# A change to a kernel

A Trainium2 kernel in raw Bass. Each change is traced through the code before it is run; then its result is given, and at the end why.

## The inputs

From the reference program:

~~~python
kernel_name = 'mk_adj_ffn_d2_adj_r2_4f2064'
~~~

The reference program's inputs, by name, type and shape:

~~~text
x: float32 [2048, 512]
adj: float32 [2048, 2048]
L0_gnn_W_seq: float32 [512, 512]
L0_gnn_a1: float32 [32]
L0_gnn_a2: float32 [32]
L0_gnn_W_out: float32 [512, 512]
L0_gnn_b_out: float32 [512]
L0_ffn_gate_w: float32 [512, 8]
L0_ffn_w_gate: float32 [8, 512, 384]
L0_ffn_w_up: float32 [8, 512, 384]
L0_ffn_w_down: float32 [8, 384, 512]
L1_ffn_Wr: float32 [512, 8]
L1_ffn_br: float32 [8]
L1_ffn_W1: float32 [8, 512, 2048]
L1_ffn_b1: float32 [8, 2048]
L1_ffn_W2: float32 [8, 2048, 512]
L1_ffn_b2: float32 [8, 512]
~~~

## The kernel

This version passes the check below. Parts that the changes do not touch are left out, as marked.

~~~python
from contextlib import ExitStack
import concourse.bass as bass
from concourse import mybir
F32 = mybir.dt.float32
F32R = mybir.dt.float32r
BF16 = mybir.dt.bfloat16
FP8 = mybir.dt.float8e4
U32 = mybir.dt.uint32
I32 = mybir.dt.int32
ALU = mybir.AluOpType
ACT = mybir.ActivationFunctionType
AX = mybir.AxisListType
RMAX = bass.bass_isa.ReduceOp.max
P = 128
N = 2048
D = 512
NT = N // P
KD = D // P
H = 16
DH = D // H
C1 = DH + 1
E = 8
TOPK = 2
I0 = 384
KI = I0 // P
BR = 256
NB0 = N * TOPK // BR + E - 1
HID = 2048
CAP = N * TOPK // E
CT = CAP // P
WC = D + 2 * H
EPS = 1e-5
SLOPE = 0.2
BIG = 1e30
TIE = 64.0
FAR = 1.0e6
SENT = 16 * NT * TOPK
START = 3
def rounds(eng, total, period, step, tail=2, head=0):
# ... lines 40 to 50 left out
GROUPS = [slice(0, 2), slice(2, 4)] + FOURS[1:]
GROUP_OF = [g for g, tiles in enumerate(GROUPS) for _ in range(tiles.start, tiles.stop)]
def members(tiles):
    return range(tiles.start, tiles.stop)
class Chain:
    def __init__(self, eng, sem, passed=None):
        self.eng, self.sem, self.n, self.off, self.passed = eng, sem, 0, 0, passed
    def link(self, ins):
        self.n += 1
        ins.then_inc(self.sem, 1)
        self.hold()
    def hold(self):
        self.eng.wait_ge(self.sem, self.off + self.n)
        if self.passed is not None:
            self.eng.sem_inc(self.passed, 1)
    def loop(self, i, per_round):
        self.off = i * per_round
# ... lines 68 to 72 left out
class Ctx:
    def __init__(self, nc, stack, tag):
        self.nc, self.stack, self.tag = nc, stack, tag
    def sb(self, name, shape, dt=F32):
        return self.stack.enter_context(self.nc.sbuf_tensor(f"{self.tag}_{name}", shape, dt))
    def ps(self, name, shape, dt=F32):
        return self.stack.enter_context(self.nc.psum_tensor(f"{self.tag}_{name}", shape, dt))
    def sem(self, name):
        s = self.nc.alloc_semaphore(f"{self.tag}_{name}")
        SPENT.append(s)
        return s
# ... lines 84 to 110 left out
def newton_rsqrt(ch, out, root, value, t):
    ch.link(ch.eng.reciprocal(out, root))
    ch.link(ch.eng.tensor_tensor(t, out, out, ALU.mult))
    ch.link(ch.eng.tensor_tensor(t, t, value, ALU.mult))
    ch.link(ch.eng.tensor_scalar(t, t, -0.5, 1.5, ALU.mult, ALU.add))
    ch.link(ch.eng.tensor_tensor(out, out, t, ALU.mult))
def norm_stats(nc, tag, bn, mean, rstd):
    with ExitStack() as st:
        c = Ctx(nc, st, tag)
        mv = c.sb("mv", [P, NT, 2])
        var = c.sb("var", [P, NT])
        root = c.sb("root", [P, NT])
        t = c.sb("t", [P, NT])
        ch_s, var_ready, root_ready = c.sem("chain"), c.sem("var_ready"), c.sem("root_ready")
        with nc.Block() as block:
            @block.vector
            def _(dve):
                ch = Chain(dve, ch_s)
                for n in range(NT):
                    dve.bn_aggr(mv[:, n, :], bn[:, n, :]).then_inc(ch_s, 1)
                ch.n = NT
                dve.wait_ge(ch_s, NT)
                ch.link(dve.tensor_copy(mean[:], mv[:, :, 0]))
                dve.tensor_scalar(var[:], mv[:, :, 1], EPS, None, ALU.add).then_inc(var_ready, 1)
                dve.wait_ge(root_ready, 1)
                newton_rsqrt(ch, rstd[:], root[:], var[:], t[:])
            @block.scalar
            def _(act):
                act.wait_ge(var_ready, 1)
                act.activation(root[:], var[:], ACT.Sqrt).then_inc(root_ready, 1)
# ... lines 141 to 145 left out
        mm = pe.matmul(out, al, bh, start=False, stop=(j == n - 1))
# ... lines 147 to 149 left out
    def put(item, then=()):
# ... lines 151 to 170 left out
        a_spare, prod, s1T, xn = spare[:, 0:N], spare[:, N:2 * N], spare[0:H, 2 * N:3 * N], spare[:, 3 * N:3 * N + 2 * D]
# ... lines 172 to 180 left out
        var, root, tmp = (c.sb(n, [P, NT]) for n in ("var", "root", "tmp"))
        mv = c.sb("mv", [P, NT, 2])
        diag = prod[:, 0:2 * P].bitcast(BF16).rearrange("p (t n) -> p t n", n=P)
        dif, pos = (prod[:, n * NT * H:(n + 1) * NT * H].rearrange("p (t h) -> p t h", h=H) for n in (1, 2))
# ... lines 185 to 187 left out
        xT = [c.ps(f"xT{u}", [P, KD, P]) for u in range(2)]
# ... lines 189 to 192 left out
        loaded = [c.sem(f"loaded{r}") for r in range(3)]
        cast, turned, evacuated = (c.sem(n) for n in ("cast", "turned", "evacuated"))
        varied, rooted, normed, x_turned, high, low = (
            c.sem(n) for n in ("varied", "rooted", "normed", "x_turned", "high", "low"))
        summed, copied, scored, misc_set, maxed, posed = (
            c.sem(n) for n in ("summed", "copied", "scored", "misc_set", "maxed", "posed"))
# ... lines 199 to 202 left out
        done.cast, done.turned, done.evacuated, done.summed, done.copied, done.scored = cast, turned, evacuated, summed, copied, scored
# ... lines 204 to 291 left out
            def high_part(p):
                act.wait_ge(x_turned, p + 1)
                if p >= 2:
                    act.wait_ge(summed, 2 * p - 2)
                act.copy(hi[p % 2][:], xT[p % 2][:]).then_inc(high, 1)
# ... lines 297 to 361 left out
            def low_part(p):
                dve.wait_ge(high, p + 1)
                dve.tensor_tensor(lo[p % 2][:], xT[p % 2][:], hi[p % 2][:], ALU.subtract).then_inc(low, 1)
# ... lines 365 to 436 left out
            def turn(p):
                pe.wait_ge(normed, p + 1)
                if p >= 2:
                    pe.wait_ge(low, p - 1)
                for j in range(KD):
                    mm = pe.transpose(xT[p % 2][:, j, :], xn[:, (p % 2) * D + j * P:(p % 2) * D + (j + 1) * P], k.ident[:])
                mm.then_inc(x_turned, 1)
# ... lines 444 to 488 left out
    high = upper(vals)
# ... lines 490 to 498 left out
def attention(nc, k, adj8, mask, s1_row, vals, seq, ea, eb, g, ns2, big_s2, s1_rows, tables, tags, total, rows_in, spilled, done,
              x, x_next, x_in, W_out, w_next, w_in):
    HB = NT // 2
    HW = N // 2
# ... lines 503 to 506 left out
        return sum(len(at) for at in COMPARED[:h]) + sum(j <= last for j in COMPARED[h])
# ... lines 508 to 512 left out
        h, last = f // len(SPLIT), 4 * SPLIT[f % len(SPLIT)] + 3
# ... lines 514 to 524 left out
        high = upper(vals)
        sums = c.sb("sums", [P, HB, 2 * C1])
        num = c.sb("num", [P, HB, C1])
        acc = [c.ps(f"acc{u}", [P, HB, 256]) for u in range(2)]
# ... lines 529 to 693 left out
        def _(sp):
            for sync, _, _, _, _ in stages:
                sync(sp)
        @block.gpsimd
        def _(pool):
            for _, gpsimd, _, _, _ in stages:
                gpsimd(pool)
        @block.scalar
        def _(act):
            for _, _, scalar, _, _ in stages:
                scalar(act)
        @block.vector
        def _(dve):
            for _, _, _, vector, _ in stages:
                vector(dve)
        @block.tensor
        def _(pe):
            for _, _, _, _, tensor in stages:
                tensor(pe)
# ... lines 713 to 716 left out
    k.ident = c.sb("ident", [P, P])
    k.identb = c.sb("identb", [P, P], BF16)
    k.before = c.sb("before", [P, P], BF16)
    k.ones = c.sb("ones", [P, P], BF16)
    k.zerob = c.sb("zerob", [P, P], BF16)
    k.zeros = c.sb("zeros", [P, D])
    k.expert_id = c.sb("expert_id", [P, E])
# ... lines 724 to 732 left out
        bias = c.sb("bias", [P, D])
# ... lines 734 to 740 left out
        xT = [c.ps(f"xT{u}", [P, KD, P]) for u in range(2)]
        out = [c.ps(f"out{u}", [P, D]) for u in range(2)]
        loaded, w_split, w_high = c.sem("loaded"), c.sem("w_split"), c.sem("w_high")
        iso_ready, counted, columns, corrected = (c.sem(n) for n in ("iso_ready", "counted", "columns", "corrected"))
# ... lines 745 to 747 left out
        turned, high, low, summed = c.sem("turned"), c.sem("high"), c.sem("low"), c.sem("summed")
        staged, biased, negated, exped, added = c.sem("staged"), c.sem("biased"), c.sem("negated"), c.sem("exped"), c.sem("added")
        with nc.Block() as block:
            @block.sync
            def _(sp):
                sp.dma_start(bias[:], b_out.rearrange("(a d) -> a d", a=1).to_broadcast([P, D])).then_inc(loaded, 16)
# ... lines 754 to 774 left out
                def high_part(t, u):
                    act.wait_ge(turned, START + t + 1)
                    act.wait_ge(summed, START + t - 1)
                    act.copy(hi[u][:], xT[u][:]).then_inc(high, 1)
# ... lines 779 to 800 left out
                def low_part(t, u):
                    dve.wait_ge(high, t + 1)
                    dve.tensor_tensor(lo[u][:], xT[u][:], hi[u][:], ALU.subtract).then_inc(low, 1)
# ... lines 804 to 842 left out
                def turn(t, u):
                    pe.wait_ge(staged, t + 1)
                    for j in range(KD):
                        mm = pe.transpose(xT[u][:, j, :], tile[:, u, j * P:(j + 1) * P], k.ident[:])
                    mm.then_inc(turned, 1)
# ... lines 848 to 859 left out
def route(nc, k, tag, x_sb, mean, rstd, W_r, b_r, xn, put_at, get_from, weight, block_expert, table=None, spill=None, tag_of=None):
    capped = block_expert is None
    NG = len(GROUPS)
    G = max(g.stop - g.start for g in GROUPS)
# ... lines 864 to 866 left out
        bias = c.sb("bias", [P, E])
        xT = [c.sb(f"xT{u}", [P, KD, G, P]) for u in range(2)]
        lgT = c.sb("lgT", [E, NT, P])
        logits = c.sb("logits", [P, NT, E])
        best = c.sb("best", [P, NT, 8])
        best_id = c.sb("best_id", [P, NT, 8], U32)
        chosen = c.sb("chosen", [P, NT, TOPK])
        hot = [c.sb(f"hot{q}", [P, NT, E]) for q in range(TOPK)]
        sel = c.sb("sel", [P, NT, E], BF16)
        gap = c.sb("gap", [P, NT])
        tail = c.sb("tail", [P, NT])
        before_tile = c.sb("before_tile", [P, NT + 1, E])
        pos = c.sb("pos", [P, NT, E])
        keep = c.sb("keep", [P, NT, E])
# ... lines 881 to 886 left out
        slot = c.sb("slot", [P, TOPK, NT])
        kept = c.sb("kept", [P, TOPK, NT])
        far = c.sb("far", [P, TOPK, NT])
        xT_ps = [c.ps(f"xT_ps{u}", [P, KD, P]) for u in range(2)]
        lgT_ps = [c.ps(f"lgT_ps{u}", [E, G, P]) for u in range(2)]
        lg_ps = c.ps("lg_ps", [P, NT, E])
        rank_ps = c.ps("rank_ps", [P, NT, E])
        total_ps = c.ps("total_ps", [P, NT, E])
        loaded, stored, normed, turned, copied, scored, score_kept, backed = (
            c.sem(x) for x in ("loaded", "stored", "normed", "turned", "copied", "scored", "score_kept", "backed"))
        chosen_s, ranked, placed, put, gapped, exped, ch_s = (
            c.sem(x) for x in ("chosen", "ranked", "placed", "put", "gapped", "exped", "chain"))
# ... lines 899 to 902 left out
            def _(sp):
                sp.dma_start(w[:], W_r.rearrange("(k p) e -> p k e", p=P)).then_inc(loaded, 16)
                if b_r is not None:
                    sp.dma_start(bias[:], b_r.rearrange("(a d) -> a d", a=1).to_broadcast([P, E])).then_inc(loaded, 16)
                if spill is not None:
                    for q in range(4):
                        sp.dma_start(spill[512 * q:512 * q + 512, :].rearrange("(t p) d -> p t d", p=P),
                                     x_sb[:, 4 * q:4 * q + 4, :]).then_inc(stored, 16)
                    sp.wait_ge(stored, 64)
            if capped:
                @block.gpsimd
                def _(pool):
                    for q in range(TOPK):
                        pool.iota(tag_of[:, q, :, 0], pattern=[[P, NT]], base=0, channel_multiplier=1,
                                  allow_small_or_imprecise_dtypes=True).then_inc(token_set, 1)
                    for g in range(NG):
                        pool.wait_ge(placed, g + 1)
                        dispatch(pool, xn, put_at, table, put, members(GROUPS[g]))
                    pool.wait_ge(token_set, TOPK)
                    pool.wait_ge(tagged, 1)
                    pool.wait_ge(put, SENT)
            @block.scalar
            def _(act):
                def keep_scores(g):
                    act.wait_ge(scored, g + 1)
                    act.copy(lgT[:, GROUPS[g], :], lgT_ps[g % 2][:, 0:len(members(GROUPS[g])), :]).then_inc(score_kept, 1)
# ... lines 929 to 941 left out
                def turn(g):
                    for n in members(GROUPS[g]):
                        pe.wait_ge(normed, n + 1)
                        if n >= 2:
                            pe.wait_ge(copied, n - 1)
                        for j in range(KD):
                            mm = pe.transpose(xT_ps[n % 2][:, j, :], xn[:, n, j * P:(j + 1) * P], k.ident[:])
                        mm.then_inc(turned, 1)
                def score(g):
                    pe.wait_ge(copied, GROUPS[g].stop)
                    if g >= 2:
                        pe.wait_ge(score_kept, g - 1)
                    for j in range(KD):
                        mm = pe.matmul(lgT_ps[g % 2][:, 0:len(members(GROUPS[g])), :], w[:, j, :], xT[g % 2][:, j, 0:len(members(GROUPS[g])), :], start=(j == 0), stop=(j == KD - 1))
                    mm.then_inc(scored, 1)
                def rank(g):
                    pe.wait_ge(chosen_s, g + 1)
                    tiles = GROUPS[g]
                    pe.matmul(rank_ps[:, tiles, :], k.before[:], sel[:, tiles, :], start=True, stop=True)
                    pe.matmul(total_ps[:, tiles, :], k.ones[:], sel[:, tiles, :], start=True, stop=True).then_inc(ranked, 1)
                def turn_back(g):
                    pe.wait_ge(score_kept, g + 1)
                    for n in members(GROUPS[g]):
                        mm = pe.transpose(lg_ps[:, n, :], lgT[:, n, :], k.ident[0:E, 0:E])
                    mm.then_inc(backed, 1)
# ... lines 967 to 982 left out
                def spread(row, n):
                    return row.rearrange("p (a e) -> p a e", a=1).to_broadcast([P, n, E])
# ... lines 985 to 1006 left out
                def rank(g):
                    tiles = GROUPS[g]
                    dve.wait_ge(ranked, g + 1)
                    for n in members(GROUPS[g]):
                        ch.link(dve.tensor_tensor(before_tile[:, n + 1, :], before_tile[:, n, :], total_ps[:, n, :], ALU.add))
                    ch.link(dve.tensor_tensor(pos[:, tiles, :], rank_ps[:, tiles, :], before_tile[:, tiles, :], ALU.add))
                def pick(out, values, tiles):
                    for q in range(TOPK):
                        dve.tensor_tensor(t[q][:, tiles, :], hot[q][:, tiles, :], values[:, tiles, :], ALU.mult).then_inc(ch_s, 1)
                    ch.n += TOPK
                    ch.hold()
                    for q in range(TOPK):
                        dve.tensor_reduce(out[:, q, tiles], t[q][:, tiles, :], AX.X, ALU.add).then_inc(ch_s, 1)
                    ch.n += TOPK
                    ch.hold()
# ... lines 1022 to 1062 left out
def dispatch(pool, xn, put_at, table, put, tiles):
    for n in tiles:
        for q in range(TOPK):
            pool.indirect_dma_start(out=table, out_offset=bass.IndirectOffsetOnAxis(ap=put_at[:, q, n:n + 1], axis=0),
                                    in_=xn[:, n, :], in_offset=None, bounds_check=table.shape[0] - 1,
                                    oob_is_err=False).then_inc(put, 16)
def gather_rows(pool, table, get_from, y, got, added, tiles):
    R = len(got)
# ... lines 1071 to 1076 left out
def add_rows(dve, tile, y, got, added, weight, x_sb):
    R = len(got)
# ... lines 1079 to 1085 left out
def experts_gated(nc, k, block_expert, xn, put_at, table, w_gate, w_up, w_down, returned):
    SB = BR // P
# ... lines 1088 to 1099 left out
        xT_ps = c.ps("xT_ps", [P, KD, BR])
        up_ps = [c.ps(f"up_ps{m}", [P, 2, BR]) for m in range(KI)]
        y_ps = [c.ps(f"y_ps{s}", [P, D]) for s in range(SB)]
        put = c.sem("put")
        w_in = [c.sem(f"w_in{r}") for r in range(2)]
        x_in = [c.sem(f"x_in{r}") for r in range(2)]
        stored = [c.sem(f"stored{s}") for s in range(SB)]
        w_high, w_low, turned, x_high, x_split, up, gated, hidden, h_high, h_split, down, evac = (
            c.sem(n) for n in ("w_high", "w_low", "turned", "x_high", "x_split", "up", "gated", "hidden",
                               "h_high", "h_split", "down", "evac"))
# ... lines 1110 to 1153 left out
            def _(pool):
                dispatch(pool, xn, put_at, table, put, range(NT))
                pool.wait_ge(put, SENT)
# ... lines 1157 to 1259 left out
def graph_product(nc, tag, adjT_dram, adj, src, gather, degree, z_hi, z_lo, out, bn):
    HB = NT // 2
    HW = N // 2
    R = 4
    RY = 8
    with ExitStack() as st:
        c = Ctx(nc, st, tag)
        a = c.sb("a", [P, R, HW])
        at = c.sb("at", [P, R, HW], FP8)
        s = [c.sb(f"s{r}", [P, HW], F32R) for r in range(R)]
        acc = [c.ps(f"acc{b}", [P, D]) for b in range(HB)]
        loaded = [c.sem(f"loaded{r}") for r in range(R)]
        built, used, summed, read, stats = (c.sem(n) for n in ("built", "used", "summed", "read", "stats"))
        made, high, low, kept = (c.sem(n) for n in ("made", "high", "low", "kept"))
        if gather is not None:
            table, get_from, weight = gather
# ... lines 1276 to 1278 left out
            half_dinv, z_scale, mean, var, root, rstd, t = (
# ... lines 1280 to 1282 left out
            mv = c.sb("mv", [P, NT, 2])
            got = [c.sem(f"got{r}") for r in range(RY)]
            added, varied, rooted, ch_s = (c.sem(n) for n in ("added", "varied", "rooted", "chain"))
        def z_tile(j):
            return z[:, j % R, :] if gather is not None else src[:, j, :]
        with nc.Block() as block:
            @block.sync
            def _(sp):
                for half in range(2):
                    for j in range(NT):
                        if half or j >= R:
                            sp.wait_ge(built, half * NT + j - R + 1)
                        cols = slice(half * HW, (half + 1) * HW)
                        sp.dma_start(at[:, j % R, :], adjT_dram[j * P:(j + 1) * P, cols]).then_inc(loaded[j % R], 16)
                        if gather is not None:
                            sp.dma_start(a[:, j % R, :], adj[j * P:(j + 1) * P, cols]).then_inc(loaded[j % R], 16)
# ... lines 1299 to 1308 left out
                def _(pool):
                    for g in range(len(FOURS) + 1):
                        if g < len(FOURS):
                            gather_rows(pool, table, get_from, y, got, added, members(FOURS[g]))
                        for j in members(FOURS[g - 1]) if g else ():
                            build(pool, 0, j)
                    for j in range(NT):
                        build(pool, 1, j)
            @block.vector
            def _(dve):
# ... lines 1319 to 1324 left out
                def finish(half):
# ... lines 1326 to 1343 left out
                else:
# ... lines 1345 to 1353 left out
                    dve.tensor_scalar(half_dinv[:], dinv[:], 0.5, None, ALU.mult).then_inc(dinv_ready, 1)
                    dve.wait_ge(dinv_ready, 1)
                    for g, tiles in enumerate(FOURS):
                        for n in members(FOURS[g]):
                            add_rows(dve, n, y, got, added, weight, src)
                            dve.wait_ge(added, TOPK * n + TOPK)
                            ch.link(dve.bn_stats(bn[:, n, :], src[:, n, :]))
                        for n in members(FOURS[g]):
                            dve.bn_aggr(mv[:, n, :], bn[:, n, :]).then_inc(ch_s, 1)
                        ch.n += len(members(FOURS[g]))
                        ch.hold()
                        dve.tensor_scalar(var[:, tiles], mv[:, tiles, 1], EPS, None, ALU.add).then_inc(varied, 1)
                        ch.link(dve.tensor_copy(mean[:, tiles], mv[:, tiles, 0]))
                        dve.wait_ge(rooted, g + 1)
# ... lines 1368 to 1373 left out
                    dve.wait_ge(kept, NT)
# ... lines 1375 to 1377 left out
            def _(act):
                if gather is not None:
                    act.wait_ge(deg_ready, 1)
                    act.activation(root[:], deg[:], ACT.Sqrt).then_inc(deg_rooted, 1)
                    act.wait_ge(dinv_ready, 1)
                for j in range(NT):
                    if gather is not None:
                        if j % 4 == 0:
                            tiles = FOURS[j // 4]
                            act.wait_ge(varied, j // 4 + 1)
                            act.activation(root[:, tiles], var[:, tiles], ACT.Sqrt).then_inc(rooted, 1)
                        act.wait_ge(made, j + 1)
                    act.copy(z_hi[:, j, :], z_tile(j)).then_inc(high, 1)
                    if gather is not None:
                        act.activation(out[:, j, :], z_tile(j), ACT.Copy, scale=dinv[:, j:j + 1]).then_inc(kept, 1)
# ... lines 1393 to 1398 left out
            def _(pe):
                pe.sem_inc(used, R)
                pe.sem_inc(read, HB)
                with pe.Fori(0, 2) as half:
                    for j in range(NT):
                        pe.wait_ge(built, half * NT + j + 1)
                        pe.wait_ge(low, j + 1)
                        for b in range(HB):
                            if j == 0:
                                pe.wait_ge(read, half * HB + b + 1)
                            lhs = s[j % R][:, b * P:(b + 1) * P]
                            pe.matmul(acc[b][:], lhs, z_hi[:, j, :], start=(j == 0), stop=False)
                            mm = pe.matmul(acc[b][:], lhs, z_lo[:, j, :], start=False, stop=(j == NT - 1))
                            if j == NT - 1:
                                mm.then_inc(summed, 1)
                        if j < NT - 1:
# ... lines 1415 to 1420 stand in the diff
    R = 4
    with ExitStack() as st:
        c = Ctx(nc, st, "moe1")
        raw = c.sb("raw", [P, R, KD, 512])
        w_hi = [c.sb(f"w_hi{u}", [P, KD, 512], F32R) for u in range(2)]
        w_lo = [c.sb(f"w_lo{u}", [P, KD, 512], F32R) for u in range(2)]
        x = c.sb("x", [P, CT, D])
        x_hi = c.sb("x_hi", [P, KD, CAP], F32R)
        x_lo = c.sb("x_lo", [P, KD, CAP], F32R)
        hf = c.sb("hf", [P, 2, CAP])
        h_hi = [c.sb(f"h_hi{m}", [P, CAP], F32R) for m in range(HID // P)]
        h_lo = [c.sb(f"h_lo{m}", [P, CAP], F32R) for m in range(HID // P)]
        b1_rows = c.sb("b1_rows", [P, P])
        b1_col = c.sb("b1_col", [P, E, HID // P])
        b2_row = c.sb("b2_row", [P, D])
        y = c.sb("y", [P, CT, D])
        base = c.sb("base", [P, CT, D])
        tag = c.sb("tag", [P, 2, CT, 2])
        token = c.sb("token", [P, 2, CT], U32)
        xT_ps = [c.ps(f"xT_ps{u}", [P, CAP]) for u in range(2)]
        h_ps = [c.ps(f"h_ps{u}", [P, CAP]) for u in range(2)]
        y_ps = [c.ps(f"y_ps{s}", [P, D]) for s in range(CT)]
# ... lines 1443 to 1445 left out
        turned, x_high, x_low, b1_turned, b1_ready = (c.sem(n) for n in ("turned", "x_high", "x_low", "b1_turned", "b1_ready"))
# ... lines 1447 to 1449 left out
        told, tag_in, token_ready, biased, added, copied, base_in, based, final = (
            c.sem(n) for n in ("told", "tag_in", "token_ready", "biased", "added", "copied", "base_in", "based", "final"))
        with nc.Block() as block:
            @block.sync
            def _(sp):
                sp.dma_start(b1_rows[:], b1.rearrange("e (m p) -> (e m) p", p=P)).then_inc(b1_in, 16)
                def chunk(e, n):
                    src = W1[bass.ds(e, 1), :, n * 512:(n + 1) * 512] if n < NC else \
                        W2[bass.ds(e, 1), (n - NC) * 512:(n - NC + 1) * 512, :]
                    sp.dma_start(raw[:, n % R], src.rearrange("a (k p) i -> p (a k) i", p=P)).then_inc(raw_in[n % R], 16)
                def rows(e):
                    sp.dma_start(x[:], table[bass.ds(e * CAP, CAP), :].rearrange("(s p) d -> p s d", p=P)).then_inc(x_in, 16)
# ... lines 1462 to 1465 left out
                with sp.Fori(0, E - 1) as e:
                    for n in range(R, 2 * NC):
                        sp.wait_ge(w_low, 2 * NC * e + n - R + 1)
                        sp.sem_inc(passed_s, 1)
                        chunk(e, n)
                    sp.wait_ge(turned, KD * (e + 1))
                    sp.sem_inc(passed_s, 1)
                    rows(e + 1)
                    for n in range(R):
                        sp.wait_ge(w_low, 2 * NC * e + 2 * NC + n - R + 1)
                        sp.sem_inc(passed_s, 1)
                        chunk(e + 1, n)
                for n in range(R, 2 * NC):
# ... lines 1479 to 1483 left out
                    sp.dma_start(out[512 * q:512 * q + 512, :].rearrange("(p t) d -> p (t d)", p=P),
                                 total[512 * q:512 * q + 512, :].rearrange("(p t) d -> p (t d)", p=P)).then_inc(copied, 16)
                sp.wait_ge(copied, 64)
                sp.wait_ge(final, 16 * CT)
            @block.tensor
            def _(pe):
# ... lines 1490 to 1495 left out
                def turn_rows(e):
                    pe.wait_ge(x_in, 16 * (e + 1))
                    for j in range(KD):
                        if j >= 2:
                            pe.wait_ge(x_low, KD * e + j - 1)
                        for s in range(CT):
                            mm = pe.transpose(xT_ps[j % 2][:, s * P:(s + 1) * P], x[:, s, j * P:(j + 1) * P], k.ident[:])
                        mm.then_inc(turned, 1)
                def up_chunk(e, n):
                    pe.wait_ge(w_low, 2 * NC * e + n + 1)
                    for m in range(MC):
                        pe.wait_ge(act_done, (HID // P) * e + n * MC + m + 1)
                        cols = slice(m * P, (m + 1) * P)
                        mm = three_pass(pe, h_ps[m % 2][:], [(w_hi[n % 2][:, j, cols], w_lo[n % 2][:, j, cols],
                                                             x_hi[:, j, :], x_lo[:, j, :]) for j in range(KD)])
                        mm.then_inc(up, 1)
                def last_chunk():
                    e, n = E - 1, NC - 1
                    pe.wait_ge(w_low, 2 * NC * e + NC + n + 1)
                    for s in range(CT):
                        for m in range(MC):
                            pe.wait_ge(h_low, START + (HID // P) * e + n * MC + m + 1)
                            for q, (a, b) in enumerate(((h_hi, w_hi), (h_hi, w_lo), (h_lo, w_hi))):
                                mm = pe.matmul(y_ps[s][:], a[n * MC + m][:, s * P:(s + 1) * P], b[(NC + n) % 2][:, m, :],
                                               start=False, stop=(m == MC - 1 and q == 2))
                        mm.then_inc(down, 1)
                def down_chunk(e, n):
                    pe.wait_ge(w_low, 2 * NC * e + NC + n + 1)
                    for m in range(MC):
                        pe.wait_ge(h_low, START + (HID // P) * e + n * MC + m + 1)
                        for s in range(CT):
                            if n == 0 and m == 0:
                                pe.wait_ge(y_done, START + CT * e)
                            for q, (a, b) in enumerate(((h_hi, w_hi), (h_hi, w_lo), (h_lo, w_hi))):
                                mm = pe.matmul(y_ps[s][:], a[n * MC + m][:, s * P:(s + 1) * P], b[(NC + n) % 2][:, m, :],
# ... lines 1531 to 1589 left out
            def _(dve):
# ... lines 1591 to 1606 left out
                def finish(e):
                    dve.wait_ge(down, NC * (e + 1))
                    dve.wait_ge(b2_in, 16 * (e + 1))
                    dve.wait_ge(added, 16 * CT * e)
                    for s in range(CT):
                        dve.tensor_tensor(y[:, s, :], y_ps[s][:], b2_row[:], ALU.add).then_inc(biased, 1)
                    for s in range(CT):
                        dve.wait_ge(biased, CT * e + s + 1)
                        dve.tensor_scalar(y[:, s, :], y[:, s, :], tag[:, e % 2, s, 1:2], None, ALU.mult).then_inc(y_done, 1)
# ... lines 1616 to 1651 left out
            def _(pool):
# ... lines 1653 to 1658 left out
                for e in range(E):
# ... lines 1660 to 1667 left out
                    for s in range(CT):
# ... lines 1669 to 1671 left out
                        pool.indirect_dma_start(out=total, out_offset=bass.IndirectOffsetOnAxis(ap=token[:, e % 2, s:s + 1], axis=0),
                                                in_=y[:, s, :], in_offset=None, compute_op=ALU.add).then_inc(added, 16)
# ... lines 1674 to 1679 left out
                pool.wait_ge(copied, 64)
                for s in range(CT):
                    pool.wait_ge(y_done, START + CT * (E - 1) + s + 1)
                    pool.indirect_dma_start(out=out, out_offset=bass.IndirectOffsetOnAxis(ap=token[:, (E - 1) % 2, s:s + 1], axis=0),
                                            in_=y[:, s, :], in_offset=None, bounds_check=N - 1, oob_is_err=False).then_inc(final, 16)
def graph_moe_kernel(nc, x, adj, W_seq, a1, a2, W_out, b_out, gate_w, w_gate, w_up, w_down, Wr, br, W1, b1, W2, b2, out):
    rows0, rows1 = NB0 * BR, E * CAP
    def scratch(name, shape):
        return nc.dram_tensor(name, shape, F32, kind="Internal").ap()
    s1_rows = scratch("s1_rows", [H, N])
    sent0, back0 = scratch("sent0", [rows0, D]), scratch("back0", [rows0, D])
    sent1, tags1 = scratch("sent1", [rows1, D]), scratch("tags1", [rows1, 2])
    total = scratch("total", [N + P, D])
    SPENT.clear()
    adjT_dram = nc.dram_tensor("adjT_dram", [N, N], FP8, kind="Internal").ap()
    with ExitStack() as st:
        c = Ctx(nc, st, "all")
        k = make_constants(nc, c)
        mean, rstd, rowsum, colsum = (c.sb(n, [P, NT]) for n in ("mean", "rstd", "rowsum", "colsum"))
        isolated = c.sb("isolated", [P, NT])
        bn = c.sb("bn", [P, NT, 6])
        put_at, get_from = c.sb("put_at", [P, TOPK, NT], U32), c.sb("get_from", [P, TOPK, NT], U32)
        weight, tag = c.sb("weight", [P, TOPK, NT]), c.sb("tag", [P, TOPK, NT, 2])
        constants(nc, k)
        with ExitStack() as st1:
            c1 = Ctx(nc, st1, "one")
            seq = c1.sb("seq", [P, NT, H, C1])
            x_sb, block_expert = c1.sb("x", [P, NT, D]), c1.sb("block_expert", [P, NB0], I32)
            rows = seq[:].rearrange("p t h c -> p t (h c)")[:, :, 0:D]
            with ExitStack() as st2:
# ... lines 1710 to 1716 left out
                with ExitStack() as st3:
                    c3 = Ctx(nc, st3, "heads")
                    mask = [x_sb[:].rearrange("p t d -> p (t d)").bitcast(FP8).rearrange("p (t n) -> p t n", n=N),
                            c3.sb("mask1", [P, NT, N], FP8)]
# ... lines 1721 to 1723 left out
                    with ExitStack() as st4:
                        s1, s2 = (Ctx(nc, st4, "first").sb(n, [P, NT, H]) for n in ("s1", "s2"))
                        first = front(nc, k, adj, x, W_seq, a1, a2, seq, rowsum, isolated, mean, rstd, bn, adj8, mask, s1_row, vals,
                                      s1, s2, ea, eb, g, ns2, big_s2, s1_rows, adjT_dram, rows_in, spilled, done)
                    then = attention(nc, k, adj8, mask, s1_row, vals, seq, ea, eb, g, ns2, big_s2, s1_rows, [sent0, sent1], tags1,
                                     total, rows_in, spilled, done, x, x_sb, x_in, W_out, w_out, w_in)
                    run_stages(nc, (first, then))
                recycle(nc)
                project_out(nc, k, seq, w_out, w_in, b_out, x_sb, x_in, bn, adj8, isolated, colsum)
            with ExitStack() as st2:
                c2 = Ctx(nc, st2, "two")
                SPENT.extend((x_in, w_in))
                norm_stats(nc, "norm1", bn, mean, rstd)
                xn = rows
                route(nc, k, "route0", x_sb, mean, rstd, gate_w, None, xn, put_at, get_from, weight, block_expert)
                experts_gated(nc, k, block_expert, xn, put_at, sent0, w_gate, w_up, w_down, back0)
                recycle(nc)
                with ExitStack() as st3:
# ... lines 1742 to 1751 stand in the diff
        'L0_ffn_w_gate', 'L0_ffn_w_up', 'L0_ffn_w_down', 'L1_ffn_Wr', 'L1_ffn_br', 'L1_ffn_W1', 'L1_ffn_b1',
        'L1_ffn_W2', 'L1_ffn_b2']
_OUTS = [((2048, 512), 'float32')]
def kernel(**inputs):
    import numpy as _np
    import concourse.bacc as _bacc
    from concourse import mybir as _mybir
    from concourse.bass_utils import run_bass_kernel_spmd as _run
    nc = _bacc.Bacc("TRN2", target_bir_lowering=False, num_devices=1)
    arrays, args = {}, []
    for name in _INS:
        a = _np.ascontiguousarray(inputs[name])
        arrays[f"in_{name}_dram"] = a
        args.append(nc.dram_tensor(f"in_{name}_dram", a.shape, _mybir.dt.from_np(a.dtype), kind="ExternalInput").ap())
    for i, (shape, dtype) in enumerate(_OUTS):
# ... lines 1767 to 1772 left out
~~~

## The check

Each version is built for the chip and then run in the instruction-level simulator with its race detector on. The run must end, and the outputs must be finite and agree with the reference within bounds. A version can fail by a data race, a semaphore race, a deadlock, NaN or inf, wrong values, a read of memory that it has not written, or a refusal by the build. The simulator fills memory that was never written with NaN and refuses most reads of bytes that still belong to an earlier tile.

## Change 1, to the kernel above

~~~diff
--- before.py
+++ after.py
@@ -1415,6 +1415,274 @@
                             mm.then_inc(used, 1)
                     pe.wait_ge(summed, half * HB + HB)
                     pe.sem_inc(used, 1)
+PARTS = 4
+TAKEN = [slice(0, 4), slice(4, 8), slice(8, 11), slice(11, 13), slice(13, 15), slice(15, 16)]
+TAKEN_OF = [g for g, tiles in enumerate(TAKEN) for _ in range(tiles.start, tiles.stop)]
+TURN_AT = [20, 36, 47, 55, 62, 66]
+SCORE_AT = [25, 41, 51, 58, 64, 67]
+BACK_AT = [27, 43, 53, 60, 65, 69]
+RANK_AT = [30, 46, 56, 62, 68, 70]
+def product_route(nc, k, adjT_dram, src, x_sb, z_hi, z_lo, W_r, b_r, xn, put_at, table, spill, tag_of):
+    R = 3
+    RS = 2
+    NG = len(TAKEN)
+    with ExitStack() as st:
+        c = Ctx(nc, st, "prod")
+        at = c.sb("at", [P, NT, N], FP8)
+        s = [c.sb(f"s{r}", [P, NT, P], F32R) for r in range(RS)]
+        w = c.sb("w", [P, KD, E])
+        bias = c.sb("bias", [P, E])
+        G = max(g.stop - g.start for g in TAKEN)
+        xT = c.sb("xT", [P, KD, G, P])
+        lgT = c.sb("lgT", [E, 2, G, P])
+        small = {n: c.sb(n, [P, NT, E]) for n in ("logits", "best", "hot0", "hot1", "pos", "keep", "t0", "t1")}
+        logits, best, pos, keep = (small[n] for n in ("logits", "best", "pos", "keep"))
+        hot, t = [small["hot0"], small["hot1"]], [small["t0"], small["t1"]]
+        best_id = c.sb("best_id", [P, NT, 8], U32)
+        chosen = c.sb("chosen", [P, NT, TOPK])
+        sel = c.sb("sel", [P, NT, E], BF16)
+        gap, tail, mean, rstd, var, root, tn = (c.sb(n, [P, NT]) for n in ("gap", "tail", "mean", "rstd", "var", "root", "tn"))
+        bn, mv = c.sb("bn", [P, NT, 6]), c.sb("mv", [P, NT, 2])
+        before_tile = c.sb("before_tile", [P, NT + 1, E])
+        first_slot = c.sb("first_slot", [P, E])
+        slot, kept, far, weight = (c.sb(n, [P, TOPK, NT]) for n in ("slot", "kept", "far", "weight"))
+        acc = [c.ps(f"acc{r}", [P, D]) for r in range(R)]
+        xT_ps = [c.ps(f"xT_ps{u}", [P, KD, P]) for u in range(2)]
+        lgT_ps = [c.ps(f"lgT_ps{u}", [E, G, P]) for u in range(2)]
+        counts = c.ps("counts", [P, 3, NT, E])
+        lg_ps, rank_ps, total_ps = (counts[:, q] for q in range(3))
+        at_in, loaded, stored, built, high, low, summed, finished = (
+            c.sem(n) for n in ("at_in", "loaded", "stored", "built", "high", "low", "summed", "finished"))
+        varied, rooted, normed, turned, copied, scored, score_kept, backed = (
+            c.sem(n) for n in ("varied", "rooted", "normed", "turned", "copied", "scored", "score_kept", "backed"))
+        chosen_s, ranked, placed, put, gapped, exped, tagged, token_set, ch_s = (
+            c.sem(n) for n in ("chosen_s", "ranked", "placed", "put", "gapped", "exped", "tagged", "token_set", "chain"))
+        with nc.Block() as block:
+            @block.sync
+            def _(sp):
+                for q in range(4):
+                    sp.dma_start(at[:, :, 512 * q:512 * q + 512],
+                                 adjT_dram[:, 512 * q:512 * q + 512].rearrange("(t p) n -> p t n", p=P)).then_inc(at_in, 16)
+                    if q:
+                        continue
+                    sp.dma_start(w[:], W_r.rearrange("(k p) e -> p k e", p=P)).then_inc(loaded, 16)
+                    sp.dma_start(bias[:], b_r.rearrange("(a d) -> a d", a=1).to_broadcast([P, E])).then_inc(loaded, 16)
+                    sp.wait_ge(at_in, 16)
+                for tiles in TAKEN:
+                    sp.wait_ge(finished, tiles.stop)
+                    sp.dma_start(spill[P * tiles.start:P * tiles.stop, :].rearrange("(t p) d -> p t d", p=P),
+                                 x_sb[:, tiles, :]).then_inc(stored, 16)
+                sp.wait_ge(stored, 16 * NG)
+            @block.gpsimd
+            def _(pool):
+                for q in range(TOPK):
+                    pool.iota(tag_of[:, q, :, 0], pattern=[[P, NT]], base=0, channel_multiplier=1,
+                              allow_small_or_imprecise_dtypes=True).then_inc(token_set, 1)
+                for g in range(NG):
+                    pool.wait_ge(placed, g + 1)
+                    dispatch(pool, xn, put_at, table, put, members(TAKEN[g]))
+                pool.wait_ge(token_set, TOPK)
+                pool.wait_ge(tagged, 1)
+                pool.wait_ge(put, SENT)
+            @block.scalar
+            def _(act):
+                def high_part(j):
+                    act.copy(z_hi[:, j, :], src[:, j, :]).then_inc(high, 1)
+                def strip(b):
+                    if b >= RS:
+                        act.wait_ge(summed, b - RS + 1)
+                    act.wait_ge(at_in, 16 * (b // 4 + 1))
+                    act.activation(s[b % RS][:], at[:, :, b * P:(b + 1) * P], ACT.Copy, scale=-1.0).then_inc(built, 1)
+                def take_root(g):
+                    act.wait_ge(varied, g + 1)
+                    act.activation(root[:, TAKEN[g]], var[:, TAKEN[g]], ACT.Sqrt).then_inc(rooted, 1)
+                def keep_turned(n):
+                    g = TAKEN_OF[n]
+                    act.wait_ge(turned, n + 1)
+                    if g:
+                        act.wait_ge(scored, g)
+                    act.copy(xT[:, :, n - TAKEN[g].start, :], xT_ps[n % 2][:]).then_inc(copied, 1)
+                def keep_scores(g):
+                    act.wait_ge(scored, g + 1)
+                    if g >= 2:
+                        act.wait_ge(backed, g - 1)
+                    act.copy(lgT[:, g % 2, 0:len(members(TAKEN[g])), :], lgT_ps[g % 2][:, 0:len(members(TAKEN[g])), :]).then_inc(score_kept, 1)
+                for j in range(NT):
+                    high_part(j)
+                    if j in (6, 9):
+                        strip((6, 9).index(j))
+                for at_slot in range(PARTS, RANK_AT[-1] + 1):
+                    if at_slot % PARTS == 0 and at_slot // PARTS + RS - 1 < NT:
+                        strip(at_slot // PARTS + RS - 1)
+                    for g in range(NG):
+                        n = TAKEN[g].start + at_slot - TURN_AT[g]
+                        if at_slot == PARTS * TAKEN[g].stop:
+                            take_root(g)
+                        if n in members(TAKEN[g]):
+                            keep_turned(n)
+                        if at_slot == SCORE_AT[g]:
+                            keep_scores(g)
+                act.wait_ge(gapped, 1)
+                act.activation(tail[:], gap[:], ACT.Exp).then_inc(exped, 1)
+            @block.tensor
+            def _(pe):
+                pe.sem_inc(finished, R)
+                def product(b, j):
+                    if j == 0:
+                        pe.wait_ge(built, b + 1)
+                        pe.wait_ge(finished, b + 1)
+                    lhs = s[b % RS][:, j, :]
+                    pe.matmul(acc[b % R][:], lhs, z_hi[:, j, :], start=(j == 0), stop=False)
+                    mm = pe.matmul(acc[b % R][:], lhs, z_lo[:, j, :], start=False, stop=(j == NT - 1))
+                    if j == NT - 1:
+                        mm.then_inc(summed, 1)
+                def turn(n):
+                    pe.wait_ge(normed, n + 1)
+                    if n >= 2:
+                        pe.wait_ge(copied, n - 1)
+                    for j in range(KD):
+                        mm = pe.transpose(xT_ps[n % 2][:, j, :], xn[:, n, j * P:(j + 1) * P], k.ident[:])
+                    mm.then_inc(turned, 1)
+                def score(g):
+                    pe.wait_ge(copied, TAKEN[g].stop)
+                    if g >= 2:
+                        pe.wait_ge(score_kept, g - 1)
+                    n = len(members(TAKEN[g]))
+                    for j in range(KD):
+                        mm = pe.matmul(lgT_ps[g % 2][:, 0:n, :], w[:, j, :], xT[:, j, 0:n, :], start=(j == 0), stop=(j == KD - 1))
+                    mm.then_inc(scored, 1)
+                def turn_back(g):
+                    pe.wait_ge(score_kept, g + 1)
+                    for n in members(TAKEN[g]):
+                        mm = pe.transpose(lg_ps[:, n, :], lgT[:, g % 2, n - TAKEN[g].start, :], k.ident[0:E, 0:E])
+                    mm.then_inc(backed, 1)
+                def rank(g):
+                    pe.wait_ge(chosen_s, g + 1)
+                    tiles = TAKEN[g]
+                    pe.matmul(rank_ps[:, tiles, :], k.before[:], sel[:, tiles, :], start=True, stop=True)
+                    pe.matmul(total_ps[:, tiles, :], k.ones[:], sel[:, tiles, :], start=True, stop=True).then_inc(ranked, 1)
+                def beside(at_slot):
+                    for g in range(NG):
+                        n = TAKEN[g].start + at_slot - TURN_AT[g]
+                        if at_slot == RANK_AT[g]:
+                            rank(g)
+                        if at_slot == BACK_AT[g]:
+                            turn_back(g)
+                        if at_slot == SCORE_AT[g]:
+                            score(g)
+                        if n in members(TAKEN[g]):
+                            turn(n)
+                for j in range(NT):
+                    pe.wait_ge(low, j + 1)
+                    for b in range(2):
+                        product(b, j)
+                pe.wait_ge(loaded, 32)
+                for b in range(2, NT):
+                    for j in range(NT):
+                        product(b, j)
+                        if j % (NT // PARTS) == NT // PARTS - 1:
+                            beside(PARTS * b + j // (NT // PARTS))
+                for at_slot in range(PARTS * NT, RANK_AT[-1] + 1):
+                    beside(at_slot)
+            @block.vector
+            def _(dve):
+                ch = Chain(dve, ch_s)
+                ch.link(dve.memset(before_tile[:, 0, :], 0.0))
+                ch.link(dve.tensor_scalar(first_slot[:], k.expert_id[:], float(CAP), None, ALU.mult))
+                def spread(row, n):
+                    return row.rearrange("p (a e) -> p a e", a=1).to_broadcast([P, n, E])
+                def low_part(j):
+                    dve.wait_ge(high, j + 1)
+                    dve.tensor_tensor(z_lo[:, j, :], src[:, j, :], z_hi[:, j, :], ALU.subtract).then_inc(low, 1)
+                def finish(b):
+                    dve.wait_ge(summed, b + 1)
+                    dve.tensor_tensor(x_sb[:, b, :], acc[b % R][:], x_sb[:, b, :], ALU.add).then_inc(finished, 1)
+                    dve.wait_ge(finished, R + b + 1)
+                    ch.link(dve.bn_stats(bn[:, b, :], x_sb[:, b, :]))
+                    ch.link(dve.bn_aggr(mv[:, b, :], bn[:, b, :]))
+                def normalize(g):
+                    tiles = TAKEN[g]
+                    dve.tensor_scalar(var[:, tiles], mv[:, tiles, 1], EPS, None, ALU.add).then_inc(varied, 1)
+                    ch.link(dve.tensor_copy(mean[:, tiles], mv[:, tiles, 0]))
+                    dve.wait_ge(rooted, g + 1)
+                    newton_rsqrt(ch, rstd[:, tiles], root[:, tiles], var[:, tiles], tn[:, tiles])
+                    for n in members(tiles):
+                        dve.tensor_scalar(xn[:, n, :], x_sb[:, n, :], mean[:, n:n + 1], rstd[:, n:n + 1],
+                                          ALU.subtract, ALU.mult).then_inc(normed, 1)
+                def choose(g):
+                    tiles, n = TAKEN[g], len(members(TAKEN[g]))
+                    dve.wait_ge(backed, g + 1)
+                    ch.link(dve.tensor_tensor(logits[:, tiles, :], lg_ps[:, tiles, :], spread(bias[:], n), ALU.add))
+                    for m in members(tiles):
+                        dve.max(best[:, m, :], logits[:, m, :]).then_inc(ch_s, 1)
+                    ch.n += n
+                    ch.hold()
+                    for m in members(tiles):
+                        dve.max_index(best_id[:, m, :], best[:, m, :], logits[:, m, :]).then_inc(ch_s, 1)
+                    ch.n += n
+                    ch.hold()
+                    ch.link(dve.tensor_copy(chosen[:, tiles, :], best_id[:, tiles, 0:TOPK]))
+                    for q in range(TOPK):
+                        dve.tensor_tensor(hot[q][:, tiles, :], spread(k.expert_id[:], n),
+                                          chosen[:, tiles, q:q + 1].to_broadcast([P, n, E]), ALU.is_equal).then_inc(ch_s, 1)
+                    ch.n += TOPK
+                    ch.hold()
+                    dve.tensor_tensor(sel[:, tiles, :], hot[0][:, tiles, :], hot[1][:, tiles, :], ALU.add).then_inc(chosen_s, 1)
+                def pick(out, values, tiles):
+                    for q in range(TOPK):
+                        dve.tensor_tensor(t[q][:, tiles, :], hot[q][:, tiles, :], values[:, tiles, :], ALU.mult).then_inc(ch_s, 1)
+                    ch.n += TOPK
+                    ch.hold()
+                    for q in range(TOPK):
+                        dve.tensor_reduce(out[:, q, tiles], t[q][:, tiles, :], AX.X, ALU.add).then_inc(ch_s, 1)
+                    ch.n += TOPK
+                    ch.hold()
+                def place(g):
+                    tiles, n = TAKEN[g], len(members(TAKEN[g]))
+                    dve.wait_ge(ranked, g + 1)
+                    for m in members(tiles):
+                        ch.link(dve.tensor_tensor(before_tile[:, m + 1, :], before_tile[:, m, :], total_ps[:, m, :], ALU.add))
+                    ch.link(dve.tensor_tensor(pos[:, tiles, :], rank_ps[:, tiles, :], before_tile[:, tiles, :], ALU.add))
+                    ch.link(dve.tensor_scalar(keep[:, tiles, :], pos[:, tiles, :], float(CAP), None, ALU.is_lt))
+                    pick(kept, keep, tiles)
+                    ch.link(dve.tensor_tensor(pos[:, tiles, :], pos[:, tiles, :], spread(first_slot[:], n), ALU.add))
+                    pick(slot, pos, tiles)
+                    ch.link(dve.tensor_tensor(slot[:, :, tiles], slot[:, :, tiles], kept[:, :, tiles], ALU.mult))
+                    ch.link(dve.tensor_scalar(far[:, :, tiles], kept[:, :, tiles], -FAR, FAR, ALU.mult, ALU.add))
+                    ch.link(dve.tensor_tensor(far[:, :, tiles], far[:, :, tiles], slot[:, :, tiles], ALU.add))
+                    dve.tensor_copy(put_at[:, :, tiles], far[:, :, tiles]).then_inc(placed, 1)
+                for j in range(NT):
+                    low_part(j)
+                dve.wait_ge(low, NT)
+                dve.wait_ge(loaded, 32)
+                for b in range(NT):
+                    finish(b)
+                    if b + 1 == TAKEN[TAKEN_OF[b]].stop:
+                        normalize(TAKEN_OF[b])
+                    if b == 6:
+                        choose(0)
+                    if b == 7:
+                        place(0)
+                    if b == 10:
+                        choose(1)
+                    if b == 11:
+                        place(1)
+                    if b == 12:
+                        choose(2)
+                    if b == 13:
+                        place(2)
+                    if b == 14:
+                        choose(3)
+                        place(3)
+                for g in (4, 5):
+                    choose(g)
+                    place(g)
+                dve.tensor_tensor(gap[:], best[:, :, 1], best[:, :, 0], ALU.subtract).then_inc(gapped, 1)
+                dve.wait_ge(exped, 1)
+                ch.link(dve.tensor_scalar(gap[:], tail[:], 1.0, None, ALU.add))
+                ch.link(dve.reciprocal(weight[:, 0, :], gap[:]))
+                ch.link(dve.tensor_tensor(weight[:, 1, :], weight[:, 0, :], tail[:], ALU.mult))
+                dve.tensor_tensor(tag_of[:, :, :, 1], weight[:], kept[:], ALU.mult).then_inc(tagged, 1)
 def experts_mlp(nc, k, table, put_at, tag_of, tags, W1, b1, W2, b2, total, out):
     MC = D // P
     NC = HID // 512
@@ -1742,10 +2010,7 @@
                     c3 = Ctx(nc, st3, "diffuse")
                     z_hi, z_lo = c3.sb("z_hi", [P, NT, D], F32R), c3.sb("z_lo", [P, NT, D], F32R)
                     graph_product(nc, "sym", adjT_dram, adj, x_sb, (back0, get_from, weight), (rowsum, colsum), z_hi, z_lo, rows, bn)
-                    graph_product(nc, "prod", adjT_dram, None, rows, None, None, z_hi, z_lo, x_sb, bn)
-                norm_stats(nc, "norm3", bn, mean, rstd)
-                route(nc, k, "route1", x_sb, mean, rstd, Wr, br, xn, put_at, get_from, weight, None, table=sent1,
-                      spill=total, tag_of=tag)
+                    product_route(nc, k, adjT_dram, rows, x_sb, z_hi, z_lo, Wr, br, xn, put_at, sent1, total, tag)
         recycle(nc)
         experts_mlp(nc, k, sent1, put_at, tag, tags1, W1, b1, W2, b2, total, out)
 _INS = ['x', 'adj', 'L0_gnn_W_seq', 'L0_gnn_a1', 'L0_gnn_a2', 'L0_gnn_W_out', 'L0_gnn_b_out', 'L0_ffn_gate_w',
~~~

### Trace

1. The diff in order.
- Hunk 1 adds the schedule tables `TAKEN`, `TURN_AT`, `SCORE_AT`, `BACK_AT`, `RANK_AT`, and `product_route`. Its SBUF is `at`, `s[2]`, `xT`, `lgT` and small tiles. Its PSUM is `acc[3]`, `xT_ps[2]`, `lgT_ps[2]`, `counts`. It adds new semaphores and five engine programs.
- The sync program loads `at` in four pieces on `at_in`, loads `w` and `bias`, and spills `x_sb` by `finished`.
- The gpsimd program writes tags and dispatches. Scalar builds `z_hi`, strips, roots and copies. Tensor does the products, turns, scores and ranks. Vector does the low parts, `finish`, normalize, choose, place and the weights.
- Hunk 2 replaces the second `graph_product`, `norm_stats` and `route` by one call.

2. PSUM space. `acc` has 512 fp32, one bank each: 3. `xT_ps` is 4*128 fp32: 2 banks. `lgT_ps` is 4*128 fp32: 2 banks. `counts` is 3*16*8*4 = 1536 B: 1 bank. The sum is 8 of 8, so it fits. Each matmul output stays within one bank. GpSimd and DMA touch no PSUM.

3. SBUF space. The big pieces per partition are `at` 32 KiB, `s` 16, `z_hi` and `z_lo` 64, `x` 32, `seq` 33, `xT` 8, `lgT` 4. That is 189 KiB before small tiles and constants. The exact total depends on left-out lines such as those of `make_constants`, so it cannot be formed; nothing printed exceeds the roughly 208 KiB of the Trainium skill's SBUF page.

4. Does the strip schedule block? Scalar runs `strip(0)` after j=6 and `strip(1)` after j=9. At slot 4 it runs `strip(2)`, waiting `summed` >= 1; at slot 28 `strip(8)` waits 7; at slot 56 `strip(15)` waits 14. Tensor needs `built` >= b+1, and product b-2 has always ended by then. `high` for j up to 9 is issued before those strips, so vector's `low` progresses. No cycle here.

5. Do the group slots block? For g=0, `finish(3)` leads to `varied` 1, `take_root(0)` at slot 16, `normed` 4, turns at 20 to 23, score 25, back 27, and `choose(0)` after `finish(6)`, whose `summed` 7 comes before `beside(27)`. Rank is at 30, and `place(0)` follows `finish(7)` at `summed` 8. A middle group, g=2: `choose(2)` waits for back at slot 53, inside b=13, which needs `finished` >= 14, that is `finish(10)`. Rank at 56 is inside b=14 and needs `finish(11)`. Both are earlier on vector. For g=3, back at 60 is in b=15, which needs `finish(12)`; `choose(3)` follows `finish(14)`. The last group has turn 66, score 67, back 69 and rank 70, all after the products. `keep_scores(4)` precedes `take_root(5)` in slot 64, and its score needs only `copied` 15. No deadlock.

6. Are the recycled buffers safe? `keep_turned` waits `scored` >= g before overwriting the single `xT`. `keep_scores` waits `backed` >= g-1 before reusing `lgT[g % 2]`. `score` waits `score_kept` >= g-1. `turn` waits `copied` >= n-1. Product b waits `finished` >= b+1 with R=3 pre-added, so b=3 needs one real finish, that of b=0, which held `acc[0]`. These close.

7. The pre-added count needs checking at every other waiter. Tensor runs `pe.sem_inc(finished, R)`, adding 3. Vector adds 1 per `finish(b)` and itself waits `dve.wait_ge(finished, R + b + 1)`, which includes the offset. Sync waits `sp.wait_ge(finished, tiles.stop)`, without it.

8. By hand: for `TAKEN[0]` the wait is 4. The value after tensor's increment is 3, and after `finish(0)` is 4. Sync then issues the DMA that reads `x_sb[:, 0:4, :]`. Only tile 0 holds the product. `finish(1)`, `finish(2)` and `finish(3)` still write `x_sb[:, b, :]`. For `TAKEN[1]` the wait 8 is met after five finishes, with tiles 5 to 7 outstanding. For `TAKEN[5]` the wait 16 is met after thirteen finishes, before `finish(15)`.

9. Can something else order that spill after the writes? Sync has no other wait between the loads and `sp.wait_ge(stored, 16 * NG)`. Vector never waits on `stored`. `finish(1)` waits only `summed` >= 2, from tensor. Thus the DMA read of tiles 1 to 3 and vector's in-place write of the same bytes have no edge in either direction. The spill may also send the pre-product rows into `total`, so values would be wrong as well.

10. Is this itself a semaphore race? The tensor increment of 3 precedes every `summed`, and each vector increment follows one, so the values come in a fixed order. The threshold is plainly too low rather than ambiguous.

11. `at_in` has a second weakness. Sync waits 16 after q=0, then issues q=1, 2, 3 together on the same semaphore. Scalar waits 32 for `strip(4)` and 48 for `strip(8)`. The Trainium skill's DMA page warns that DMAs in flight on one semaphore can fill each other's counts, so `at_in` >= 32 does not prove q=1 landed. That is a possible semaphore race. `strip(4)` comes at slot 12, after `summed` 3, while the spill is released after `summed` 1.

12. The shared `counts` bank: `turn_back(1)` at slot 43 writes it, while `place(0)` reads `total_ps`. `turn_back(1)` follows `normalize(1)`, which vector issues before `place(0)`, and product b=10 needs only `finish(7)`. No semaphore orders the two; only several slots of matmuls lie between. The PSUM page asks for guarding by bank and quadrant, so this is a further possible conflict of the same class.

13. Weighing. The schedule avoids deadlock and the PSUM space fits. The spill that ignores the pre-added 3 is unordered on every schedule and is reached around the first finishes, ahead of the `at_in` wait at 32. A data race on `x_sb` is forecast, with the shared `at_in` as the main rival.

Verdict before the run: it fails with a data race (chance of passing: 4 in 100).

### Result

The version failed with a data race.

~~~text
RaceCondition: Single-core race (core 0)
WRITE(one_x) without proper synchronization with prior op READ(one_x) that updates prod_stored to 16, but this WRITE only waited on prod_stored >= 0 since its last clear or decrement (21 increments before that are not counted). The prior op is SDMA packets on HWDGE queue of SP (qSPDynamicHW) engines 0,1,2,3,4,5,6,7,8,9,10,11,12,13,14,15 (#289 on engine 0).
Prior Instruction I-14524 :  SP DMACopy wait:S[prod_finished]>=4 out=[dt.float32@total_set:[[512, 128], [65536, 4], [1, 512]]] in=[dt.float32@one_x_set:[[8192, 128], [512, 4], [1, 512]]] queue=qSPDynamicHW mode=Copy oob_is_err=True cce_op=AluOpType.bypass single_packet=False ant_dge_precooked=True  update:S[prod_stored]+=16
Current Instruction I-15563 : DVE TensorTensor wait:S[prod_summed]>=2 out=[dt.float32@one_x_set+512:[[8192, 128], [1, 512]]] in=[dt.float32@prod_acc1_set:[[512, 128], [1, 512]], dt.float32@one_x_set+512:[[8192, 128], [1, 512]]] op=AluOpType.add  update:S[prod_finished]++1
~~~

## Trying a fix

Steps 7 to 9 found it: I-14524 is the first spill, released by S[prod_finished]>=4, and I-15563 is `finish(1)`, its destination offset 512. The spill wait must add `R`. Steps 11 and 12 hold too, so `at_in` pieces are serialized and `turn_back` waits on `placed`.

~~~diff
--- before.py
+++ after.py
@@ -1465,4 +1465,5 @@
                                  adjT_dram[:, 512 * q:512 * q + 512].rearrange("(t p) n -> p t n", p=P)).then_inc(at_in, 16)
                     if q:
+                        sp.wait_ge(at_in, 16 * (q + 1))
                         continue
                     sp.dma_start(w[:], W_r.rearrange("(k p) e -> p k e", p=P)).then_inc(loaded, 16)
@@ -1470,5 +1471,5 @@
                     sp.wait_ge(at_in, 16)
                 for tiles in TAKEN:
-                    sp.wait_ge(finished, tiles.stop)
+                    sp.wait_ge(finished, R + tiles.stop)
                     sp.dma_start(spill[P * tiles.start:P * tiles.stop, :].rearrange("(t p) d -> p t d", p=P),
                                  x_sb[:, tiles, :]).then_inc(stored, 16)
@@ -1554,4 +1555,6 @@
                 def turn_back(g):
                     pe.wait_ge(score_kept, g + 1)
+                    if g:
+                        pe.wait_ge(placed, g)
                     for n in members(TAKEN[g]):
                         mm = pe.transpose(lg_ps[:, n, :], lgT[:, g % 2, n - TAKEN[g].start, :], k.ident[0:E, 0:E])
~~~

The spill waits become 7, 11, 14, 16, 18 and 19, and 19 is exactly 3 plus 16, so they are reachable and follow every write they read. Each `at_in` piece lands before the next is issued. The new `placed` wait risks a deadlock, but rank slots 30, 46, 56, 62 and 68 precede back slots 43, 53, 60, 65 and 69, and the needed `finish` calls come earlier. A hidden fault elsewhere remains the main risk. Chance of passing: 86 in 100.

The patched version passed the check.

The run confirms that the patched version ends race-free in the simulator; it was not run on a chip. The spill line cures the reported fault. The `at_in` and `turn_back` hunks were not tested alone, so neither is proven necessary by this run. The `at_in` hunk adds more order than needed, since one semaphore per piece would guard `strip`; it gives up the overlap of the last three pieces' loads.

## Why change 1 failed

The rule comes from the code: an offset pre-added to a semaphore must be in every wait on it that counts real finishes. Tensor's `pe.wait_ge(finished, b + 1)` rightly leaves it out, because it spends the credit for the `acc` ring.

Before the change, the spill stood in `route`'s own block, after the blocks of `graph_product` and `norm_stats`, and needed no count of finishes. The Trainium skill's architecture overview says engines run in parallel and synchronize only through semaphores. A chip can therefore send rows lacking the product to `total`; the harm is real, though it was not run there.

The trace in hindsight. The forecast was right, by the real cause; steps 7 to 9 decided it.

Step 5 is false in "its score needs only `copied` 15": `score(4)` also waits `score_kept` >= 3. The absence of a deadlock there is unaffected. Step 4 is inexact in saying that `high` for j up to 9 is issued before those strips: `strip(0)` is issued after j=6, and only `strip(1)` after j=9. That makes no cycle either, since `strip(0)` waits only for `at_in`.

Step 3 rested on left-out lines for its total; the build produced instructions, so space was no refusal.

The doubts of steps 11 and 12 were not reported, and no run tested either alone, so the results do not settle them. The patched version closes both: sync waits for each `at_in` piece before it issues the next, and `pe.wait_ge(placed, g)` orders `turn_back` after `place`.

To carry over. When a semaphore is pre-incremented as a credit for a buffer ring, check that every wait on it that does not spend the credit, such as that of a newly added spill DMA, includes that offset, and count the finishes the first threshold really demands.
